# A change to a kernel

A Trainium2 kernel in raw Bass. Each change is traced through the code before it is run; then its result is given, and at the end why.

## The inputs

The reference program's inputs, by name, type and shape:

~~~text
x: float32 [4, 512, 256]
cond_256: float32 [4, 64]
L0_cond_Wqkv: float32 [768, 256]
L0_cond_bqkv: float32 [768]
L0_cond_Wout: float32 [256, 256]
L0_cond_bout: float32 [256]
L0_cond_Wc1: float32 [256, 320]
L0_cond_bc1: float32 [256]
L0_cond_Wc2: float32 [16, 256]
L0_cond_bc2: float32 [16]
L0_cond_We1: float32 [256, 64]
L0_cond_be1: float32 [256]
L0_cond_We2: float32 [256, 256]
L0_cond_be2: float32 [256]
L0_cond_ln_g: float32 [256]
L0_cond_ln_b: float32 [256]
L1_cond_q_right: float32 [4, 64]
L1_cond_spectral_gate: float32 [1, 1, 1, 64]
~~~

## The kernel

This version passes the check below. Parts that the changes do not touch are left out, as marked.

~~~python
from contextlib import ExitStack
import concourse.bass as bass
from concourse import mybir
ALU = mybir.AluOpType
ACT = mybir.ActivationFunctionType
AX_X = mybir.AxisListType.X
F32 = mybir.dt.float32
F32R = mybir.dt.float32r
P = 128
B, S, E = 4, 512, 256
H, HD, CD = 16, 16, 64
KT = E // P
IT = S // P
HG = 4
G = H // HG
GF = HG * HD
VW = 32
# ... lines 18 to 20 left out
SCALE = float(HD) ** -0.5
TERMS = 3
MAX_ROW = TERMS * HD
HALF = P // 2
PAIRS = H // 2
K_LO, Q_LO = 0, 2
# ... lines 27 to 29 left out
RING = 6
# ... lines 31 to 33 left out
    return b, r // GS, s % IT, r % GS // IT
def step_of(b, g, j, pp):
    return PER * b + GS * g + IT * pp + j
# ... lines 37 to 47 stand in the diff
        return range(u, u + FIRST_TILES[s])
    return range(s + LEAD, min(s + LEAD + 1, STEPS))
def smax_of(u):
    b, r = divmod(u, PER)
    return b, r // GS, r % GS // IT, r % IT
JOB_STEP = {"q0": 1 - PER, "k0": 4 - PER, "q1": 9 - PER, "k1": 12 - PER, "v0": 17 - PER, "v1": 20 - PER,
# ... lines 54 to 61 stand in the diff
               B - 2: {"back1": PER + 9, "out0": PER + 12, "out1": PER + 17, "out2": PER + 18, "out3": PER + 20},
               B - 1: {"back0": 22}}
FIRST = ("v0", "v1", "coh0", "coh1")
RANK = ["cond", *(f"max{r}" for r in range(BP)), "tokens0", "tokens1", "tokens2", "tokens3", "back0", "back1", "z",
        "field_pre", "amap0", "amap1", "field_pair", "field_logits", "out0", "out1", "out2", "out3",
        "q0", "k0", "q1", "k1", "v0", "v1", "coh0", "coh1"]
BANK_OF = {("cond", 0): 2, ("k0", 0): 1, ("k1", 0): 1, ("v1", 0): 2, ("coh1", 0): 1,
           ("z", 0): 1, ("field_pre", 0): 1, ("max3", 0): 0, ("amap1", 0): 1, ("field_pair", 0): 1, ("field_logits", 0): 1,
           ("k1", 1): 1, ("v1", 1): 1, ("back1", B - 1): 0}
def with_maxima(b):
    return {"zT": 3, "field": 6} if b == 0 else {"z": 2, "zT": 3, "field": 6}
def job_steps():
    when = {}
    for b in range(B):
        for name, t in {**JOB_STEP, **JOB_STEP_OF.get(b, {})}.items():
            if not (b == 0 and name == "max0") and not (b == B - 1 and name.startswith("out")):
                when[name, b] = PER * b + t
# ... lines 79 to 86 stand in the diff
WIDE = STEPS - LEAD + 2
def job_bank(job):
    name = job[0].rstrip("01234567")
    if name == "max":
        return BANK_OF.get(job, int(job[0][-1]) % 2)
    return BANK_OF.get(job, {"tokens": 2, "back": 1, "out": 1}.get(name, 0))
def job_banks():
    bank, before, last = {}, {}, {0: None, 1: None, 2: None}
    for job in JOB_ORDER:
        k = job_bank(job)
        bank[job], before[job], last[k] = k, last[k], job
# ... lines 98 to 100 left out
def filled_before(job):
    return sum(JOB_BANK[other] == JOB_BANK[job] for other in JOB_ORDER[:JOB_ORDER.index(job)])
def st_pair(s):
    return 1 if s >= WIDE and (s - WIDE) % 2 else 0
def st_before(s):
# ... lines 106 to 112 stand in the diff
RIGHT = [[(1, 0), (1, 1), (1, 2), (1, 3)], [(-1, 1), (1, 0), (-1, 3), (1, 2)],
         [(-1, 2), (1, 3), (1, 0), (-1, 1)], [(-1, 3), (-1, 2), (1, 1), (1, 0)]]
# ... lines 115 to 121 stand in the diff
        def sem(name):
            return ctx.enter_context(nc.semaphore(name))
        w_raw = sb("w_raw", [P, KT, 1024])
# ... lines 125 to 129 left out
        wc2 = sb("wc2", [P, KT, VW])
# ... lines 131 to 133 left out
        col = sb("col", [P, COL_END])
        pe_tab = sb("pe_tab", [P, S])
        ident = sb("ident", [P, P])
        x_tok = sb("x_tok", [P, IT, E])
        x_raw = sb("x_raw", [P, KT, S])
        x_hi = sb("x_hi", [P, 2, KT, S], F32R)
        x_lo = sb("x_lo", [P, 2, KT, S], F32R)
        qk_f = sb("qk_f", [P, 2, S])
        qk_hi = sb("qk_hi", [P, 2, S], F32R)
        qk_lo = sb("qk_lo", [P, 2, S], F32R)
        stack = sb("stack", [P, 2, PAIRS, S], F32R)
        vals = sb("vals", [P, IT, H, VW])
        hT = sb("hT", [P, KT, S])
        zs = sb("zs", [P, P])
        ez = sb("ez", [P, IT, H])
# ... lines 149 to 156 stand in the diff
        o_raw = sb("o_raw", [P, S])
        den = sb("den", [P, IT, HG])
        rden = sb("rden", [P, IT, HG])
# ... lines 160 to 175 left out
        fexp = sb("fexp", [B, S])
# ... lines 177 to 180 left out
        oT = w_raw[:, :, :].rearrange("p k n -> p (k n)").rearrange("p (b k s) -> p b k s", b=2, k=KT)
        second_f, second_hi, second_lo = (t.rearrange("p i e -> p (i e)").rearrange("p (a s) -> p a s", a=2)
                                          for t in (o_tok[:, :, :], x_tok[:, :, :], y[:, 1]))
        second_hi, second_lo = second_hi.bitcast(F32R), second_lo.bitcast(F32R)
        def rows_of(b, n):
# ... lines 186 to 192 stand in the diff
        job_ps = [ctx.enter_context(nc.psum_tensor(f"job_ps{i}", [P, S], F32)) for i in range(2)] + [o_ps]
        def st_banks(s):
            return smax_all[:, 1:3] if st_pair(s) else st_all[:, :, :]
        def direct_bank(pp, side):
            return ((st_all[:, 0], st_all[:, 1]), (o_ps[:, :], st_all[:, 0]))[pp][side]
        def last_out_bank(i):
            return smax_all[:, 0] if i < 2 else job_ps[1][:, :]
        scratch = nc.dram_tensor("qk_scratch", (2, 2, TERMS, P, S), F32, kind="Internal").ap()
        fa_rows = nc.dram_tensor("fa_rows", (B, S), F32, kind="Internal").ap()
        ones_copy = nc.dram_tensor("ones_copy", (1, (PAIRS - GP) * S), F32, kind="Internal").ap()
        ld_col, ld_wqk, ld_wvc, ld_w64, ld_row = map(
# ... lines 204 to 210 stand in the diff
        maxA_filled = sem("maxA_filled")
        w_hi_done, w_lo_done, x_hi_done, x_lo_done = map(sem, ("w_hi_done", "w_lo_done", "x_hi_done", "x_lo_done"))
        dir_filled, dir_hi_done, dir_lo_done = map(sem, ("dir_filled", "dir_hi_done", "dir_lo_done"))
        job_filled = [sem(f"job_filled{i}") for i in range(3)]
        qk_f_done, qk_hi_done, qk_lo_done, qk_written = map(
            sem, ("qk_f_done", "qk_hi_done", "qk_lo_done", "qk_written"))
        stack_loaded = [sem(f"stack_loaded{g}") for g in range(G)]
        ones_filled, warm_set = sem("ones_filled"), sem("warm_set")
        smax_filled, smax_reduced = sem("smax_filled"), sem("smax_reduced")
        max_rows_done, max_loaded = sem("max_rows_done"), sem("max_loaded")
        st_filled, exp_done, av_done, o_raw_done = map(sem, ("st_filled", "exp_done", "av_done", "o_raw_done"))
        v_new_done, v_ready, v_blank = sem("v_new_done"), sem("v_ready"), sem("v_blank")
        v_pairs_done, v_sum_done = sem("v_pairs_done"), sem("v_sum_done")
        h_ready, zs_done, ez_done, coh_done = map(sem, ("h_ready", "zs_done", "ez_done", "coh_done"))
        last_out_filled = sem("last_out_filled")
        norm_step, fvec_done, oT_ready = sem("norm_step"), sem("fvec_done"), sem("oT_ready")
        y_done, out_ready = sem("y_done"), sem("out_ready")
        out_stored = [sem(f"out_stored{n}") for n in range(2)]
        pool_step = sem("pool_step")
        map_spread, amap_done, wf_done = sem("map_spread"), sem("amap_done"), sem("wf_done")
        hE_done, fld_done, fpair_done, frecip_done = map(sem, ("hE_done", "fld_done", "fpair_done", "frecip_done"))
        fdev_done, fsq_done = sem("fdev_done"), sem("fsq_done")
        fpairT_done, fmax_done, fexp_done, fatt_done = map(
            sem, ("fpairT_done", "fmax_done", "fexp_done", "fatt_done"))
        fa_written, fa_loaded = sem("fa_written"), sem("fa_loaded")
        QK = ("q0", "k0", "q1", "k1")
        def read_out(job, b):
# ... lines 238 to 240 left out
            for beside, r in with_maxima(b).items():
                if job == f"max{r}":
                    return {"z": zs_done, "zT": ez_done, "field": fvec_done}[beside], b + 1
            return {
                "v": (v_new_done, 2 * b + n + 1), "max": (max_rows_done, BP * b + n + 1),
                "coh": (h_ready, KT * b + n + 1), "z": (zs_done, b + 1),
                "tokens": (norm_step, 3 * (G * b + n) + 3), "back": (oT_ready, KT * b + n + 1),
                "out": (out_ready, IT * b + n + 1), "cond": (hE_done, 4), "field_pre": (fld_done, 1),
                "amap": (amap_done, n + 1), "field_pair": (fpairT_done, 1), "field_logits": (fexp_done, 1),
            }[job.rstrip("01234567")]
        def job_due(job, b, s):
            return JOB_AT.get((job, b)) == s
# ... lines 253 to 275 stand in the diff
                    sp.wait_ge(dir_filled, 4)
                sp.dma_start(x_raw[:, :, :],
                             xT.rearrange("(k p) (b s) -> b p k s", p=P, b=B)[b]).then_inc(ld_x, 16)
            def load_tokens(b):
                wait(sp, y_done, b)
                sp.dma_start(x_tok[:, :, :], x.rearrange("b (i p) e -> b p i e", p=P)[b]).then_inc(ld_tok, 16)
            def write_hi(b, n, side):
                if b:
                    for g in (2 * n, 2 * n + 1):
                        wait(sp, stack_loaded[g], 32 * (b if g else b - 1))
# ... lines 286 to 290 left out
            def write_lo(b, n, side):
                sp.wait_ge(qk_lo_done, 4 * b + 2 * n + side + 1)
                sp.dma_start(scratch[n, side, K_LO if side else Q_LO],
                             rows_of(b, n)[2][:, side].bitcast(F32)).then_inc(qk_written, 16)
            def read_stack(b, g):
                wait(sp, st_filled, 2 * (PER * (b - 1) + GS * (g + 1)) if b else 0)
                sp.wait_ge(qk_written, 64 * (2 * b + g // 2 + 1))
                for a in range(2):
                    first = g % 2 * HG + 2 * a
                    src = scratch[g // 2].rearrange("a t (r h) s -> (t r) a h s", h=P // HD)
                    sp.dma_start(stack[a * HALF:a * HALF + MAX_ROW, :, 2 * g:2 * g + 2, :].bitcast(F32),
                                 src[:, :, first:first + 2, :]).then_inc(stack_loaded[g], 16)
# ... lines 303 to 312 stand in the diff
            def store(b, half):
                sp.wait_ge(out_ready, IT * b + 2 * half + 2)
                dst = out.rearrange("b (i p) e -> b p i e", p=P)[b]
                sp.dma_start(dst[:, 2 * half:2 * half + 2, :],
                             y[:, b % 2, 2 * half:2 * half + 2, :]).then_inc(out_stored[b % 2], 16)
# ... lines 318 to 329 stand in the diff
                write_lo(0, 1, side)
            load_x(1)
            sp.dma_start(wc2[:, :, :], wc2T.rearrange("(k p) n -> p k n", p=P)).then_inc(ld_wc2, 16)
            load_maxima(1)
            read_stack(0, 2)
            sp.dma_start(we2[:, :, :], we2T.rearrange("(k p) n -> p k n", p=P)).then_inc(ld_we2, 16)
            sp.dma_start(frow[:, :], frows.to_broadcast([B, FROW_END])).then_inc(ld_frow, 16)
            load_maxima(2)
            read_stack(0, 3)
            sp.dma_start(wo[:, :, :], woutT.rearrange("(k p) n -> p k n", p=P)).then_inc(ld_wo, 16)
            sp.dma_start(pe_tab[:, :], pe_table).then_inc(ld_pe, 16)
# ... lines 341 to 405 left out
        def _(pool):
# ... lines 407 to 411 left out
            def w_low(n, c0, c1):
                pool.wait_ge(w_hi_done, n + 1)
                nc.gpsimd.tensor_tensor(w_lo[:, :, c0:c1], w_raw[:, :, c0:c1], w_hi[:, :, c0:c1].bitcast(F32),
                                        ALU.subtract).then_inc(w_lo_done, 1)
# ... lines 416 to 419 left out
            def qk_high(b, n, side):
                qk_f_of, qk_hi_of, _ = rows_of(b, n)
# ... lines 422 to 424 left out
            def qk_low(b, n, side):
# ... lines 426 to 430 left out
                nc.gpsimd.tensor_tensor(qk_lo_of[:, side, :], qk_f_of[:, side, :], qk_hi_of[:, side, :].bitcast(F32),
                                        ALU.subtract).then_inc(qk_lo_done, 1)
            def sum_values(b):
                pool.wait_ge(v_new_done, 2 * (b + 1))
                wait(pool, fvec_done, b)
                nc.gpsimd.tensor_tensor(v_sum[:, :, :], v_new[:, 0:2], v_new[:, 2:4], ALU.add).then_inc(v_pairs_done, 1)
                pool.wait_ge(v_pairs_done, b + 1)
                nc.gpsimd.tensor_tensor(v_sum[:, 0], v_sum[:, 0], v_sum[:, 1], ALU.add).then_inc(v_sum_done, 1)
            def values(b, g):
                pool.wait_ge(v_new_done, 2 * (b + 1))
                wait(pool, av_done, IT * (G * (b - 1) + g + 1) if b else 0)
                src = v_new[:, :, g * GF:(g + 1) * GF].rearrange("p i (h d) -> p i h d", h=HG)
                part = vals[:, :, g * HG:(g + 1) * HG]
                nc.gpsimd.tensor_tensor(part[:, :, :, 0:HD], src, part[:, :, :, HD:HD + 1]
                                        .to_broadcast([P, IT, HG, HD]), ALU.mult).then_inc(v_ready, 1)
# ... lines 446 to 457 left out
            def y_product(b, k):
                if k == 0:
                    wait(pool, out_stored[b % 2], 32 * (b // 2))
                dst, a, s = y_parts(y[:, b % 2], tmp, x_tok[:, :, :], IT)[k]
                chain(nc.gpsimd.tensor_tensor(dst, a, s, ALU.mult))
            def y_sum(b, k):
                ins = nc.gpsimd.tensor_tensor(y[:, b % 2], y[:, b % 2], tmp, ALU.add)
                if k == 3:
                    ins.then_inc(y_done, 1)
                    pool.wait_ge(y_done, b + 1)
                else:
                    chain(ins)
            nc.gpsimd.memset(vals[:, :, :, :], 0.0).then_inc(v_blank, 1)
            chain(nc.gpsimd.memset(n_half[:, :], -0.5))
            chain(nc.gpsimd.memset(n_ones[:, :], 1.0))
# ... lines 473 to 481 stand in the diff
            q_T = c64[:, W64_COND:W64_GATE].rearrange("d (n c) -> d n c", n=2)
            chain(nc.gpsimd.tensor_tensor(n_sq[:, :, :], q_T, q_T, ALU.mult))
            chain(nc.gpsimd.tensor_tensor(n_s2[:, :, :], n_sq[:, :, 0:2], n_sq[:, :, 2:4], ALU.add))
            chain(nc.gpsimd.tensor_tensor(n_ss[:, :], n_s2[:, :, 0], n_s2[:, :, 1], ALU.add))
            chain(nc.gpsimd.tensor_scalar(n_ss[:, :], n_ss[:, :], 1e-8, None, ALU.add))
            chain(nc.gpsimd.tensor_tensor(n_ss[:, :], n_ss[:, :], n_half[:, :], ALU.pow))
            chain(nc.gpsimd.tensor_tensor(n_ss[:, 1:2], n_ss[:, 1:2], c64[:, W64_GATE:W64_GATE + 1], ALU.mult))
            q_in = c64[:, W64_QUAT:W64_SIGN].rearrange("d (n k c) -> d n k c", n=2, k=4)
            signs = c64[:, W64_SIGN:W64_END].rearrange("d (n k c) -> d n k c", n=2, k=4)
            chain(nc.gpsimd.tensor_tensor(quat[:, :, :, :], q_in, signs, ALU.mult))
# ... lines 492 to 502 left out
            pool.wait_ge(ld_ident, 16)
            nc.gpsimd.tensor_tensor(prod[0:CD].rearrange("d c k e -> d (c k) e"),
                                    ident[0:CD, 0:CD].unsqueeze(1).to_broadcast([CD, 16, CD]),
                                    q_map[:, :, :].rearrange("d c k -> d (c k)").unsqueeze(2)
                                    .to_broadcast([CD, 16, CD]), ALU.mult).then_inc(map_spread, 1)
# ... lines 508 to 528 left out
            nc.gpsimd.tensor_scalar(fld[:, 1, :], fld[:, 0, :], fstat[:, 1:2], None, ALU.add).then_inc(fdev_done, 1)
# ... lines 530 to 537 left out
            nc.gpsimd.tensor_tensor(fpair[:, :], pairs[:, :, 0], pairs[:, :, 1], ALU.add).then_inc(fpair_done, 1)
# ... lines 539 to 545 left out
            for b in range(B):
# ... lines 547 to 556 left out
                if b == 0:
                    pool.wait_ge(frecip_done, 1)
                    nc.gpsimd.tensor_scalar(fexp[:, :], fexp[:, :], fstat[:, 7:8], FI, ALU.mult,
                                            ALU.mult).then_inc(fatt_done, 1)
# ... lines 561 to 575 left out
        def _(act):
            def x_high(b):
                for k in range(KT):
                    act.wait_ge(ld_x_first[k], 16)
                nc.scalar.activation(x_hi[:, b % 2], x_raw[:, :, :], ACT.Copy).then_inc(x_hi_done, 2)
            def x_high_half(b, k):
                act.wait_ge(ld_x, 16 * b)
                wait(act, h_ready, KT * (b - 1))
                wait(act, v_new_done, 2 * (b - 1))
                nc.scalar.activation(x_hi[:, b % 2, k], x_raw[:, k], ACT.Copy).then_inc(x_hi_done, 1)
            def w_high(loaded, value, c0, c1):
                act.wait_ge(loaded, value)
# ... lines 588 to 594 stand in the diff
                nc.scalar.activation(rows_of(0, n)[1][:, side, :], ps[:, :], ACT.Identity,
                                     bias=col[:, m:m + 1]).then_inc(qk_hi_done, 1)
                qk_plain(0, n, side)
            def qk_plain(b, n, side):
# ... lines 599 to 601 left out
                m = COL_BQK + 2 * side + n
                nc.scalar.activation(rows_of(b, n)[0][:, side, :], ps, ACT.Identity,
                                     bias=col[:, m:m + 1]).then_inc(qk_f_done, 1)
            def max_row(b, r):
                p = BP * b + r
                if p == 0:
                    act.wait_ge(maxA_filled, 1)
                    ps = st_all[:, 1]
                else:
                    ps = filled(act, f"max{r}", b)
                wait(act, max_loaded, 32 * p)
                nc.scalar.activation(max_rows[:, :], ps[0:2 * IT, 0:P], ACT.Copy, scale=-1.0).then_inc(max_rows_done, 1)
                for beside, at in with_maxima(b).items():
                    if r == at:
                        {"z": coherence_rows, "zT": coherence_exp, "field": field_sums}[beside](b, ps[:, P:2 * P])
            def coherence_hidden(b, blk):
# ... lines 618 to 620 left out
                nc.scalar.activation(hT[:, blk, :], ps[:, :], ACT.Tanh,
                                     bias=percond[:, b, blk:blk + 1]).then_inc(h_ready, 1)
            def coherence_rows(b, ps):
                nc.scalar.activation(zs[:, :], ps, ACT.Identity,
                                     bias=col[:, COL_BC2:COL_BC2 + 1]).then_inc(zs_done, 1)
            def field_sums(b, ps):
                wait(act, oT_ready, KT * b)
                nc.scalar.activation(fvec[:, :], ps[:, 0:KT], ACT.Copy).then_inc(fvec_done, 1)
            def coherence_exp(b, ps):
                wait(act, coh_done, b)
                z4 = ps.rearrange("p (i w) -> p i w", w=VW)
                nc.scalar.activation(ez[:, :, :], z4[:, :, 0:H], ACT.Exp, scale=-1.0).then_inc(ez_done, 1)
            def attention_out(b, g):
                act.wait_ge(av_done, IT * (G * b + g + 1))
                wait(act, norm_step, 3 * (G * b + g))
                nc.scalar.activation(o_raw[:, :], o_ps[:, :], ACT.Copy).then_inc(o_raw_done, 1)
            def map_rows(n):
                ps = filled(act, f"amap{n}", 0)
                nc.scalar.activation(amap[:, 2 * n:2 * n + 2].rearrange("p c k d -> p (c k d)"), ps[:, :],
                                     ACT.Copy).then_inc(amap_done, 1)
            def field_rows():
                ps = filled(act, "field_pre", 0)
                nc.scalar.activation(fld[:, 0, :], ps[0:B, 0:E], ACT.Copy, accum_out=fstat[:, 0:1]).then_inc(fld_done, 1)
# ... lines 644 to 646 left out
            def field_turned():
                ps = filled(act, "field_pair", 0)
                nc.scalar.activation(fpairT[:, :], ps[:, 0:B], ACT.Copy).then_inc(fpairT_done, 1)
# ... lines 650 to 654 left out
            def exponentials(s):
                act.wait_ge(st_filled, 2 * (s + 1))
                if s >= RING:
                    b, g, j, _ = pair_of(s - RING)
                    act.wait_ge(av_done, IT * (G * b + g) + j + 1)
                nc.scalar.activation(probs[:, s % RING].rearrange("p a s -> p (a s)"),
                                     st_banks(s).rearrange("p a s -> p (a s)"), ACT.Exp,
                                     scale=SCALE).then_inc(exp_done, 1)
# ... lines 663 to 688 left out
                        if job_due(f"coh{blk}", b, s):
                            coherence_hidden(b, blk)
# ... lines 691 to 711 stand in the diff
                exponentials(s)
                if s:
# ... lines 714 to 720 left out
                if s == JOB_AT["field_pre", 0] + 3:
                    field_squares()
            attention_out(B - 1, G - 1)
        @block.vector
# ... lines 725 to 734 stand in the diff
                    wait(dve, v_ready, G * b)
                    wait(dve, v_sum_done, b)
                if b == 0:
                    dve.wait_ge(ld_row, 16)
                nc.vector.tensor_tensor(
                    v_new[:, 2 * half:2 * half + 2, :], ps[:, :].rearrange("p (i e) -> p i e", i=2),
                    row[:, ROW_BV:ROW_BV + E].unsqueeze(1).to_broadcast([P, 2, E]), ALU.add).then_inc(v_new_done, 1)
            def coherence(b):
                dve.wait_ge(ez_done, b + 1)
                nc.vector.tensor_scalar(coh[:, :, :], ez[:, :, :], COH_EPS / (1.0 - FI), (1.0 + COH_EPS) / (1.0 - FI),
                                        ALU.mult, ALU.add).then_inc(coh_done, 1)
            def normalise(b, g):
# ... lines 747 to 750 left out
                nc.vector.tensor_tensor(den[:, :, :], t4[:, :, :, HD],
                                        coh[:, :, g * HG:(g + 1) * HG], ALU.mult).then_inc(norm_step, 1)
# ... lines 753 to 755 left out
                nc.vector.tensor_tensor(
                    o_tok[:, :, g * GF:(g + 1) * GF].rearrange("p i (h d) -> p i h d", h=HG),
                    t4[:, :, :, 0:HD], rden[:, :, :].unsqueeze(3).to_broadcast([P, IT, HG, HD]),
                    ALU.mult).then_inc(norm_step, 1)
            def attention_back(b, blk):
# ... lines 761 to 763 left out
                nc.vector.scalar_tensor_tensor(out=oT[:, b % 2, blk, :], in0=fa_now[:, :], scalar=fvec[:, blk:blk + 1],
                                               in1=ps[:, :], op0=ALU.mult, op1=ALU.add).then_inc(oT_ready, 1)
            def output(b, i):
# ... lines 767 to 769 left out
                nc.vector.tensor_tensor(y[:, b % 2, i, :], ps[:, 0:E], y[:, b % 2, i, :], ALU.add).then_inc(out_ready, 1)
            def last_output(half):
# ... lines 772 to 774 left out
                nc.vector.tensor_tensor(dst, last_out_bank(2 * half).rearrange("p (i e) -> p i e", i=2), dst,
                                        ALU.add).then_inc(out_ready, 2)
            def reduce_scores(u):
                b, g, pp, i = smax_of(u)
                for a in range(2):
                    v = 2 * u + a
                    at = a * IT + i
# ... lines 782 to 784 left out
            def condition():
                ps = filled(dve, "cond", 0)
                for blk in range(KT):
                    nc.vector.tensor_scalar(percond[:, :, blk], ps[:, blk * B:(blk + 1) * B],
                                            col[:, COL_BC1 + blk:COL_BC1 + blk + 1], None, ALU.add).then_inc(hE_done, 1)
                    nc.vector.tensor_scalar(hE[:, blk, :], ps[:, (KT + blk) * B:(KT + blk + 1) * B],
                                            col[:, COL_BE1 + blk:COL_BE1 + blk + 1], 0.0,
                                            ALU.add, ALU.max).then_inc(hE_done, 1)
# ... lines 793 to 812 left out
            nc.vector.memset(warm[:, :], 1.0).then_inc(warm_set, 1)
            dve.wait_ge(x_hi_done, 2)
            nc.vector.tensor_tensor(x_lo[:, 0], x_raw[:, :, :], x_hi[:, 0].bitcast(F32),
                                    ALU.subtract).then_inc(x_lo_done, 1)
            dve.wait_ge(ld_col, 16)
            direct_low(0, 0)
            direct_low(0, 1)
            for u in range(IT):
# ... lines 821 to 829 stand in the diff
                    dve.wait_ge(fexp_done, 1)
                    nc.vector.reciprocal(fstat[:, 7:8], fstat[:, 6:7]).then_inc(frecip_done, 1)
                for u in smax_at(s):
# ... lines 833 to 838 left out
        def _(pe):
            def claim(job, b):
                if JOB_BEFORE[job, b] is None:
                    wait(pe, dir_lo_done, 3 if JOB_BANK[job, b] == 2 else 0)
                else:
                    pe.wait_ge(*read_out(*JOB_BEFORE[job, b]))
                return job_ps[JOB_BANK[job, b]], job_filled[JOB_BANK[job, b]]
            def split_product(out_ap, stat, mov, part):
                for n in part:
                    k, a, c = ((0, 0, 0), (1, 0, 0), (0, 0, 1), (1, 0, 1), (0, 1, 0), (1, 1, 0))[n]
                    ins = nc.tensor.matmul(out_ap, stat(a, k), mov(c, k), start=(n == 0), stop=(n == 3 * KT - 1))
# ... lines 850 to 852 left out
            def project(job, b, part=range(3 * KT)):
# ... lines 854 to 864 left out
                if kind == "v":
                    for tile in range(2):
                        i = 2 * n + tile
                        ins = split_product(ps[:, tile * E:(tile + 1) * E],
                                            lambda a, k: xs[a][:, b % 2, k, i * P:(i + 1) * P],
                                            lambda c, k: w[c][:, k, 2 * E:3 * E], part)
                else:
                    c0 = {"q": 0, "k": E, "coh": 3 * E}[kind] + n * P
                    ins = split_product(ps[:, :], lambda a, k: w[a][:, k, c0:c0 + P],
# ... lines 874 to 892 stand in the diff
            def coherence_rows(b, ps):
                pe.wait_ge(h_ready, KT * (b + 1))
                if b == 0:
                    pe.wait_ge(ld_wc2, 16)
                for k in range(KT):
                    for i in range(IT):
                        ins = nc.tensor.matmul(ps[i * VW:(i + 1) * VW, :], wc2[:, k, :], hT[:, k, i * P:(i + 1) * P],
                                               start=(k == 0), stop=(k == KT - 1))
                return ins
# ... lines 902 to 904 left out
            def field_out(b, ps):
                pe.wait_ge(v_sum_done, b + 1)
                for blk in range(KT):
                    ins = nc.tensor.matmul(ps[:, blk:blk + 1], v_sum[:, 0, blk * P:(blk + 1) * P],
                                           vals[:, 0, 0, HD:HD + 1], start=True, stop=True)
                return ins
            def maxima_rows(b, r):
                p = BP * b + r
                if p == 0:
                    pe.wait_ge(dir_lo_done, 2)
                    pe.wait_ge(ld_ident, 16)
# ... lines 916 to 919 left out
                ins = nc.tensor.transpose(ps[0:2 * IT, 0:P], maxima[:, p % 4, :], ident[:, :])
                for beside, at in with_maxima(b).items():
                    if r == at:
                        ins = {"z": coherence_rows, "zT": coherence_turned, "field": field_out}[beside](b, ps[:, P:2 * P])
                ins.then_inc(done, 1)
            def by_tokens(b, g):
                ps, done = claim(f"tokens{g}", b)
                pe.wait_ge(o_raw_done, G * b + g + 1)
                for i in range(IT):
                    ins = nc.tensor.transpose(ps[:, i * P:(i + 1) * P], o_raw[:, i * P:(i + 1) * P], ident[:, :])
                ins.then_inc(done, 1)
            def by_features(b, blk):
                ps, done = claim(f"back{blk}", b)
                pe.wait_ge(norm_step, 3 * (G * b + 2 * blk + 2))
                for i in range(IT):
                    ins = nc.tensor.transpose(ps[:, i * P:(i + 1) * P], o_tok[:, i, blk * P:(blk + 1) * P], ident[:, :])
                ins.then_inc(done, 1)
            def output(b, i):
# ... lines 938 to 941 left out
                for k in range(KT):
                    ins = nc.tensor.matmul(ps[:, 0:E], oT[:, b % 2, k, i * P:(i + 1) * P], wf[:, k, :],
                                           start=(k == 0), stop=(k == KT - 1))
                ins.then_inc(done, 1)
            def last_output(i, k):
# ... lines 947 to 953 left out
                at = i % 2 * E
                ins = nc.tensor.matmul(last_out_bank(i)[:, at:at + E], oT[:, (B - 1) % 2, k, i * P:(i + 1) * P], wf[:, k, :],
# ... lines 956 to 958 left out
            def conditions():
                ps, done = claim("cond", 0)
                pe.wait_ge(ld_w64, 16)
                for n, c0 in enumerate((W64_C1, W64_C1 + P, W64_E1, W64_E1 + P)):
                    ins = nc.tensor.matmul(ps[:, n * B:(n + 1) * B], c64[:, c0:c0 + P], c64[:, W64_COND:W64_COND + B],
                                           start=True, stop=True)
                ins.then_inc(done, 1)
# ... lines 966 to 970 left out
            def field_rows():
# ... lines 972 to 977 left out
                ins = nc.tensor.matmul(ps[0:B, 0:E], n_ones[0:1, 0:B], frow[0:1, FROW_BE2:FROW_BE2 + E], start=False,
# ... lines 979 to 989 left out
            def scores_for_max(u):
                b, g, pp, i = smax_of(u)
                if b == 0 and g == 0:
                    pe.wait_ge(dir_lo_done, 2 * (pp + 1))
                elif u % GS == 0:
                    pe.wait_ge(stack_loaded[g], 32 * (b + 1 if g else b))
                wait(pe, smax_reduced, 2 * u + 2 - SMAX)
                for a in range(2):
                    at = a * HALF
                    nc.tensor.matmul(smax_all[:, (2 * u + a) % SMAX], stack[at:at + MAX_ROW, 0, 2 * g + pp, i * P:(i + 1) * P],
                                     stack[at:at + MAX_ROW, 1, 2 * g + pp, :],
                                     start=True, stop=True).then_inc(smax_filled, 1)
            def scores(s):
                b, g, j, pp = pair_of(s)
                if j == 0:
                    pe.wait_ge(max_loaded, 32 * (s // IT + 1))
                if s == GS:
                    pe.wait_ge(ones_filled, 32)
                wait(pe, exp_done, st_before(s) + 1)
# ... lines 1009 to 1011 left out
                if s == 0:
                    pe.wait_ge(dir_lo_done, 4)
                for a in range(2):
                    at = a * HALF
# ... lines 1016 to 1018 left out
            def weigh_values(n):
                b, g, j = n // (G * IT), n // IT % G, n % IT
                pe.wait_ge(exp_done, step_of(b, g, j, 1) + 1)
                if j == 0:
                    if n == 0:
                        pe.wait_ge(v_blank, 2)
                        pe.wait_ge(*read_out("v1", 0))
                    pe.wait_ge(v_ready, G * b + g + 1)
                    wait(pe, norm_step, 3 * (G * b + g))
                for h in range(HG):
                    a, pp = divmod(h, 2)
                    ins = nc.tensor.matmul(o_ps[h * VW:(h + 1) * VW, :], vals[:, j, HG * g + h, :],
                                           probs[:, step_of(b, g, j, pp) % RING, a, :], start=(j == 0),
                                           stop=(j == IT - 1))
                ins.then_inc(av_done, 1)
            def first_jobs(s):
                for job in ("v0", "v1", "coh0", "coh1"):
                    if job_due(job, 0, s):
                        project(job, 0)
            def small_jobs(s):
# ... lines 1039 to 1047 left out
                        if job_due(f"back{blk}", b, s):
                            by_features(b, blk)
                if job_due("z", 0, s):
# ... lines 1051 to 1058 stand in the diff
                for n in range(2):
                    if job_due(f"amap{n}", 0, s):
                        map_rows(n)
# ... lines 1062 to 1067 left out
                        if job_due(f"out{i}", b, s):
                            output(b, i)
                for b in range(1, B):
# ... lines 1071 to 1115 stand in the diff
            by_tokens(B - 1, G - 1)
            by_features(B - 1, 1)
            for i in range(IT):
                last_output(i, 1)
def kernel(x, cond_256, L0_cond_Wqkv, L0_cond_bqkv, L0_cond_Wout, L0_cond_bout, L0_cond_Wc1, L0_cond_bc1,
           L0_cond_Wc2, L0_cond_bc2, L0_cond_We1, L0_cond_be1, L0_cond_We2, L0_cond_be2, L0_cond_ln_g,
           L0_cond_ln_b, L1_cond_q_right, L1_cond_spectral_gate):
    import numpy as np
# ... lines 1124 to 1128 left out
    zeros = lambda *shape: np.zeros(shape, np.float32)
# ... lines 1130 to 1137 left out
    w64 = np.concatenate([f(L0_cond_We1).T, f(L0_cond_Wc1)[:, E:].T, q_left.T, q_right.T,
                          f(L1_cond_spectral_gate).reshape(CD, 1), parts.reshape(CD, 32), signs.reshape(CD, 32)],
                         axis=1)
    by_part = lambda a: a.reshape(4, P // HD, HD, -1).transpose(0, 2, 1, 3).reshape(2 * E, -1)
    wqkv, bqkv = f(L0_cond_Wqkv), f(L0_cond_bqkv)
    def direct(a):
        a = a[:2 * E].reshape(2, H, HD, -1)
        placed = zeros(2, 2, 2, HALF, a.shape[-1])
        for half in range(2):
# ... lines 1147 to 1170 stand in the diff
    aps = [nc.dram_tensor(name, a.shape, F32, kind="ExternalInput").ap() for name, a in arrays.items()]
    out = nc.dram_tensor("out", (B, S, E), F32, kind="ExternalOutput").ap()
    build(nc, *aps, out)
    return run_bass_kernel_spmd(nc, [arrays], core_ids=[0]).results[0]["out"]
~~~

## The check

Each version is built for the chip and then run in the instruction-level simulator with its race detector on. The run must end, and the outputs must be finite and agree with the reference within bounds. A version can fail by a data race, a semaphore race, a deadlock, NaN or inf, wrong values, a read of memory that it has not written, or a refusal by the build. The simulator fills memory that was never written with NaN and refuses most reads of bytes that still belong to an earlier tile. The race detector takes semaphore waits and drains, with what follows from them, as order. Queue order serves between TensorE's matmuls and transposes, except in the row-tile case below; on another engine it does not order a compute instruction's write after an earlier compute instruction's read, whatever the distance. It also counts as data races, when nothing orders them, two engines on one PSUM bank and 32-partition quadrant, reads included; two matmuls from different row tiles of one tiling mode into one bank and quadrant; and two Pool instructions in which different Q7 cores both read or both write the same 16 partitions, the cores being counted from each operand's start partition. A wait on an engine's compute instruction covers its earlier compute instructions. Most reads of SBUF or PSUM bytes last written under another tensor's name are refused, padding included.

## Change 1, to the kernel above

~~~diff
--- before.py
+++ after.py
@@ -37,11 +37,11 @@
 def av_step(n):
     return GS * (n // IT) + IT + 1 + n % IT
 AHEAD = 6
-FIRST_TILES = (2, 0, 1, 1, 2, 1, 1, 2, 1, 2)
+FIRST_TILES = (1, 1, 0, 1, 1, 2, 1, 2, 1, 2, 1, 2)
 LEAD = AHEAD + sum(FIRST_TILES) - len(FIRST_TILES)
 GP = 2
 BP = G * GP
-TWICE = tuple(s for s, n in enumerate(FIRST_TILES) if n == 2)
+WARM = 4
 def smax_at(s):
     if s < len(FIRST_TILES):
         u = AHEAD + sum(FIRST_TILES[:s])
@@ -54,8 +54,8 @@
             "coh0": 25 - PER, "coh1": 28 - PER, **{f"max{r}": IT * r - 5 for r in range(BP)},
             "tokens0": 11, "tokens1": 19, "tokens2": 27, "tokens3": PER + 3, "back0": 27, "back1": PER + 11,
             "out0": PER + 18, "out1": PER + 26, "out2": PER + 34, "out3": PER + 42}
-JOB_STEP_OF = {0: {"q0": -4, "k0": -3, "q1": -2, "k1": -1, "cond": -1, "v0": 0, "max1": 1, "v1": 1, "coh0": 2,
-                   "coh1": 3, "max2": 5, "z": 5, "amap0": 6, "max3": 8, "amap1": 10, "field_pre": 13,
+JOB_STEP_OF = {0: {"q0": -4, "k0": -3, "q1": -2, "k1": -1, "cond": -1, "v0": 0, "max1": 2, "v1": 1, "coh0": 2,
+                   "coh1": 3, "max2": 6, "z": 5, "amap0": 6, "max3": 9, "amap1": 10, "max4": 12, "field_pre": 13,
                    "field_pair": 21, "field_logits": 24, "back0": 35},
                1: {"q0": 9 - PER, "k0": 12 - PER, "q1": 17 - PER, "k1": 18 - PER, "v0": 20 - PER, "coh0": 25 - PER,
                    "v1": 26 - PER, "coh1": 28 - PER},
@@ -79,8 +79,7 @@
     return when
 JOB_AT = job_steps()
 def job_rank(job):
-    at = JOB_AT[job]
-    return at, at in TWICE and job[0] not in FIRST, RANK.index(job[0])
+    return JOB_AT[job], job[0] not in FIRST or job[1] > 0, RANK.index(job[0])
 JOB_ORDER = sorted(JOB_AT, key=job_rank)
 LAST_OUT = STEPS - GS + 1
 LAST_OUT_STEPS = {LAST_OUT + i: i for i in range(IT)}
@@ -106,7 +105,7 @@
     return s - 2 if s >= WIDE + 1 else s - 1
 ROW_BV, ROW_BOUT, ROW_END = 0, 256, 512
 FROW_BE2, FROW_LNG, FROW_LNB, FROW_END = 0, 256, 512, 768
-COL_BQK, COL_BC1, COL_BE1, COL_LOW, COL_BC2, COL_END = 0, 4, 6, 8, 10, 11
+COL_BQK, COL_BC1, COL_BE1, COL_LOW, COL_BC2, COL_DIR, COL_DIR_LOW, COL_END = 0, 4, 6, 8, 10, 11, 15, 19
 W64_E1, W64_C1, W64_COND, W64_QR, W64_GATE, W64_QUAT, W64_SIGN, W64_END = 0, 256, 512, 516, 520, 521, 553, 585
 LEFT = [[(1, 0), (-1, 1), (-1, 2), (-1, 3)], [(1, 1), (1, 0), (-1, 3), (1, 2)],
         [(1, 2), (1, 3), (1, 0), (-1, 1)], [(1, 3), (-1, 2), (1, 1), (1, 0)]]
@@ -115,7 +114,7 @@
 def wait(eng, sem, value):
     if value > 0:
         eng.wait_ge(sem, value)
-def build(nc, x, xT, wqkvT, wc1T, wdirT, wc2T, we2T, woutT, w64, rows, frows, cols, pe_table, identity, ones, direct_bias, out):
+def build(nc, x, xT, wqkT, wvcT, wdir, wc2T, we2T, woutT, w64, rows, frows, cols, pe_table, identity, ones, out):
     with ExitStack() as ctx:
         def sb(name, shape, dt=F32):
             return ctx.enter_context(nc.sbuf_tensor(name, shape, dt))
@@ -149,8 +148,7 @@
         coh = sb("coh", [P, IT, H])
         maxima = sb("maxima", [P, 4, 2 * IT])
         max_rows = sb("max_rows", [2 * IT, P], F32R)
-        warm = sb("warm", [1, S])
-        dbias = sb("dbias", [1, 2 * E])
+        warm = sb("warm", [P, E])
         probs = sb("probs", [P, RING, 2, S])
         v_new = sb("v_new", [P, IT, E])
         v_sum = sb("v_sum", [P, 2, E])
@@ -186,7 +184,7 @@
             if (b, n) == (0, 1):
                 return second_f, second_hi, second_lo
             return qk_f[:, :, :], qk_hi[:, :, :], qk_lo[:, :, :]
-        w_dir = y[:, 0].rearrange("p i e -> p (i e)").rearrange("p (k m) -> p k m", k=KT)
+        w_dir = y[:, 0].rearrange("p i e -> p (i e)").rearrange("p (n a k m) -> p n a k m", n=2, a=2, k=KT)
         smax_all = ctx.enter_context(nc.psum_tensor("smax_ps", [P, SMAX, S], F32))
         st_all = ctx.enter_context(nc.psum_tensor("st_ps", [P, 2, S], F32))
         o_ps = ctx.enter_context(nc.psum_tensor("o_ps", [P, S], F32))
@@ -204,7 +202,7 @@
             sem, ("ld_col", "ld_wqk", "ld_wvc", "ld_w64", "ld_row"))
         ld_frow = sem("ld_frow")
         ld_we2, ld_wc2, ld_ident, ld_pe, ld_wo = map(sem, ("ld_we2", "ld_wc2", "ld_ident", "ld_pe", "ld_wo"))
-        ld_ones, ld_dbias = sem("ld_ones"), sem("ld_dbias")
+        ld_ones = sem("ld_ones")
         ld_wdir = [sem(f"ld_wdir{pp}") for pp in range(2)]
         ld_x, ld_tok = sem("ld_x"), sem("ld_tok")
         ld_x_first = [sem(f"ld_x_first{k}") for k in range(KT)]
@@ -253,23 +251,28 @@
         def filled(eng, job, b):
             eng.wait_ge(job_filled[JOB_BANK[job, b]], filled_before((job, b)) + 1)
             return job_ps[JOB_BANK[job, b]]
+        def maxima_to_stack(eng, p):
+            for a in range(2):
+                at = a * HALF + MAX_ROW
+                eng.dma_start(stack[at:at + 1, 0, p % BP, :].bitcast(F32).rearrange("o (i p) -> o i p", p=P),
+                              max_rows[a * IT:(a + 1) * IT, :].bitcast(F32)).then_inc(max_loaded, 16)
         block = ctx.enter_context(nc.Block())
         @block.sync
         def _(sp):
-            wdir = wdirT.rearrange("(k p) n -> p k n", p=P)
-            qk_w = wqkvT.rearrange("(k p) n -> p k n", p=P)
-            sp.dma_start(dbias[:, :], direct_bias).then_inc(ld_dbias, 16)
-            sp.dma_start(w_dir[:, :, 0:E], wdir[:, :, 0:E]).then_inc(ld_wdir[0], 16)
+            sp.dma_start(w_dir[:, 0], wdir[0]).then_inc(ld_wdir[0], 16)
             sp.dma_start(col[:, :], cols).then_inc(ld_col, 16)
-            sp.wait_ge(ld_x_first[0], 16)
-            sp.dma_start(w_dir[:, :, E:2 * E], wdir[:, :, E:2 * E]).then_inc(ld_wdir[1], 16)
+            sp.dma_start(w_dir[:, 1], wdir[1]).then_inc(ld_wdir[1], 16)
+            sp.dma_start(ident[:, :], identity).then_inc(ld_ident, 16)
             sp.dma_start(ones_copy, ones).then_inc(ld_ones, 16)
-            sp.dma_start(ident[:, :], identity).then_inc(ld_ident, 16)
-            sp.dma_start(w_raw[:, :, 2 * E:3 * E], qk_w[:, :, 2 * E:3 * E]).then_inc(ld_wvc, 16)
-            sp.dma_start(w_raw[:, :, 3 * E:4 * E],
-                         wc1T[0:E, :].rearrange("(k p) n -> p k n", p=P)).then_inc(ld_wvc, 16)
+            sp.dma_start(w_raw[:, :, 2 * E:4 * E],
+                         wvcT.rearrange("(k p) n -> p k n", p=P)).then_inc(ld_wvc, 16)
             sp.dma_start(c64[:, :], w64).then_inc(ld_w64, 16)
             sp.dma_start(row[:, :], rows.to_broadcast([P, ROW_END])).then_inc(ld_row, 16)
+            sp.wait_ge(ld_ones, 16)
+            for a in range(2):
+                at = a * HALF + MAX_ROW
+                sp.dma_start(stack[at:at + 1, 1, GP:PAIRS].bitcast(F32),
+                             ones_copy.rearrange("o (n s) -> o n s", s=S)).then_inc(ones_filled, 16)
             def load_x(b):
                 wait(sp, x_lo_done, b)
                 if b == 1:
@@ -303,10 +306,7 @@
             def load_maxima(p):
                 sp.wait_ge(max_rows_done, p + 1)
                 wait(sp, st_filled, 2 * IT * (p - BP + 1))
-                for a in range(2):
-                    at = a * HALF + MAX_ROW
-                    sp.dma_start(stack[at:at + 1, 0, p % BP, :].bitcast(F32).rearrange("o (i p) -> o i p", p=P),
-                                 max_rows[a * IT:(a + 1) * IT, :].bitcast(F32)).then_inc(max_loaded, 16)
+                maxima_to_stack(sp, p)
             def load_field(b):
                 wait(sp, oT_ready, KT * b)
                 sp.dma_start(fa_now[:, :], fa_rows[b:b + 1].to_broadcast([P, S])).then_inc(fa_loaded, 16)
@@ -318,12 +318,6 @@
             for side in range(2):
                 write_hi(0, 0, side)
                 write_lo(0, 0, side)
-            load_maxima(0)
-            sp.wait_ge(ld_ones, 16)
-            for a in range(2):
-                at = a * HALF + MAX_ROW
-                sp.dma_start(stack[at:at + 1, 1, GP:PAIRS].bitcast(F32),
-                             ones_copy.rearrange("o (n s) -> o n s", s=S)).then_inc(ones_filled, 16)
             read_stack(0, 1)
             for side in range(2):
                 write_hi(0, 1, side)
@@ -473,9 +467,9 @@
             pool.wait_ge(v_blank, 1)
             nc.gpsimd.memset(vals[:, :, :, HD:HD + 1], 1.0).then_inc(v_blank, 1)
             w_low(0, 0, 2 * E)
+            w_low(1, 2 * E, 4 * E)
             qk_low(0, 0, 0)
             qk_low(0, 0, 1)
-            w_low(1, 2 * E, 4 * E)
             qk_low(0, 1, 0)
             qk_low(0, 1, 1)
             pool.wait_ge(ld_w64, 16)
@@ -588,7 +582,10 @@
                 nc.scalar.activation(w_hi[:, :, c0:c1], w_raw[:, :, c0:c1], ACT.Copy).then_inc(w_hi_done, 1)
             def direct_high(pp, side):
                 act.wait_ge(dir_filled, 2 * pp + side + 1)
-                nc.scalar.activation(stack[:, side, pp, :], direct_bank(pp, side), ACT.Copy).then_inc(dir_hi_done, 1)
+                n = 2 * pp + side
+                nc.scalar.activation(stack[:, side, pp, :], direct_bank(pp, side), ACT.Identity,
+                                     scale=col[:, COL_LOW + side:COL_LOW + side + 1],
+                                     bias=col[:, COL_DIR_LOW + n:COL_DIR_LOW + n + 1]).then_inc(dir_hi_done, 1)
             def qk_first(n, side):
                 ps = filled(act, QK[2 * n + side], 0)
                 m = COL_BQK + 2 * side + n
@@ -691,21 +688,22 @@
             for k in range(KT):
                 act.dma_start(x_raw[:, k, :], xT.rearrange("(k p) (b s) -> b k p s", p=P, b=B)[0, k]
                               ).then_inc(ld_x_first[k], 16)
-            act.dma_start(w_raw[:, :, 0:2 * E], wqkvT.rearrange("(k p) n -> p k n", p=P)[:, :, 0:2 * E]
-                          ).then_inc(ld_wqk, 16)
+            act.dma_start(w_raw[:, :, 0:2 * E], wqkT.rearrange("(k p) n -> p k n", p=P)).then_inc(ld_wqk, 16)
             act.wait_ge(warm_set, 1)
-            nc.scalar.activation(zs[0:1, 0:1], warm[:, 0:1], ACT.Exp)
+            nc.scalar.activation(zs[0:1, 0:1], warm[0:1, 0:1], ACT.Exp)
             x_high(0)
+            act.wait_ge(ld_col, 16)
             direct_high(0, 0)
+            direct_high(0, 1)
             w_high(ld_wqk, 16, 0, 2 * E)
-            act.wait_ge(ld_col, 16)
-            direct_high(0, 1)
+            direct_high(1, 0)
+            w_high(ld_wvc, 16, 2 * E, 4 * E)
+            direct_high(1, 1)
             qk_first(0, 0)
-            w_high(ld_wvc, 32, 2 * E, 4 * E)
+            max_row(0, 0)
+            act.wait_ge(max_rows_done, 1)
+            maxima_to_stack(act, 0)
             qk_first(0, 1)
-            direct_high(1, 0)
-            max_row(0, 0)
-            direct_high(1, 1)
             qk_first(1, 0)
             qk_first(1, 1)
             for s in range(STEPS):
@@ -725,10 +723,12 @@
         def _(dve):
             def direct_low(pp, side):
                 ps = direct_bank(pp, side)
-                dve.wait_ge(dir_hi_done, 2 * pp + side + 1)
-                nc.vector.scalar_tensor_tensor(out=stack[:, side, pp, :], in0=stack[:, side, pp, :].bitcast(F32),
-                                               scalar=col[:, COL_LOW + side:COL_LOW + side + 1], in1=ps,
-                                               op0=ALU.mult, op1=ALU.add).then_inc(dir_lo_done, 1)
+                n = 2 * pp + side
+                dve.wait_ge(dir_hi_done, n + 1)
+                nc.vector.scalar_tensor_tensor(out=stack[:, side, pp, :], in0=ps,
+                                               scalar=col[:, COL_DIR + n:COL_DIR + n + 1],
+                                               in1=stack[:, side, pp, :].bitcast(F32),
+                                               op0=ALU.add, op1=ALU.subtract).then_inc(dir_lo_done, 1)
             def values(b, half):
                 ps = filled(dve, f"v{half}", b)
                 if half == 0:
@@ -821,9 +821,9 @@
                 reduce_scores(u)
             direct_low(1, 0)
             direct_low(1, 1)
-            condition()
             for u in range(IT, AHEAD):
                 reduce_scores(u)
+            condition()
             for s in range(STEPS):
                 read_jobs(s - 1)
                 if s == JOB_AT["field_logits", 0] + 2:
@@ -874,19 +874,13 @@
                                         lambda c, k: xs[c][:, b % 2, k, :], part)
                 if part[-1] == 3 * KT - 1:
                     ins.then_inc(done, 1)
-            def direct_bias_rows(pp, side):
-                if pp == side == 0:
-                    pe.wait_ge(ld_dbias, 16)
-                    pe.wait_ge(warm_set, 1)
-                c0 = (2 * pp + side) * P
-                nc.tensor.matmul(direct_bank(pp, side), dbias[:, c0:c0 + P], warm[:, :], start=True, stop=False)
             def direct(pp, side, k):
                 if k == 0:
                     pe.wait_ge(ld_wdir[pp], 16)
+                    wait(pe, dir_lo_done, 1 if pp and side else 0)
                 if pp == side == 0:
                     pe.wait_ge(ld_x_first[k], 16)
-                c0 = (2 * pp + side) * P
-                ins = nc.tensor.matmul(direct_bank(pp, side), w_dir[:, k, c0:c0 + P], x_raw[:, k, :], start=False,
+                ins = nc.tensor.matmul(direct_bank(pp, side), w_dir[:, pp, side, k], x_raw[:, k, :], start=(k == 0),
                                        stop=(k == KT - 1))
                 if k == KT - 1:
                     ins.then_inc(dir_filled, 1)
@@ -1051,8 +1045,7 @@
                     ps, done = claim("z", 0)
                     coherence_rows(0, ps[:, 0:P]).then_inc(done, 1)
             def jobs(s):
-                if s not in TWICE:
-                    first_jobs(s)
+                first_jobs(s)
                 small_jobs(s)
                 if job_due("field_pre", 0, s):
                     field_rows()
@@ -1071,45 +1064,40 @@
                     for job in QK + ("v0", "v1", "coh0", "coh1"):
                         if job_due(job, b, s):
                             project(job, b)
-            direct_bias_rows(0, 0)
-            direct_bias_rows(0, 1)
+            pe.wait_ge(warm_set, 1)
+            for _ in range(WARM):
+                nc.tensor.matmul(o_ps[:, 0:E], warm[:, 0:P], warm[:, :], start=True, stop=True)
             direct(0, 0, 0)
             direct(0, 0, 1)
             direct(0, 1, 0)
             direct(0, 1, 1)
+            direct(1, 0, 0)
+            direct(1, 0, 1)
+            scores_for_max(0)
+            direct(1, 1, 0)
+            scores_for_max(1)
+            direct(1, 1, 1)
+            scores_for_max(2)
             project("q0", 0, range(2 * KT))
-            direct_bias_rows(1, 0)
-            scores_for_max(0)
-            direct(1, 0, 0)
+            scores_for_max(3)
             project("q0", 0, range(2 * KT, 3 * KT))
-            scores_for_max(1)
             project("k0", 0)
-            scores_for_max(2)
-            direct(1, 0, 1)
-            scores_for_max(3)
-            pe.wait_ge(dir_lo_done, 1)
-            direct_bias_rows(1, 1)
-            direct(1, 1, 0)
             maxima_rows(0, 0)
-            direct(1, 1, 1)
-            conditions()
             project("q1", 0)
             scores_for_max(4)
             project("k1", 0)
             scores_for_max(5)
+            conditions()
             for s in range(STEPS):
                 scores(s)
-                if s in TWICE:
-                    scores_for_max(smax_at(s)[0])
-                    first_jobs(s)
-                    scores_for_max(smax_at(s)[1])
-                else:
-                    for u in smax_at(s):
-                        scores_for_max(u)
+                for u in smax_at(s)[:1]:
+                    scores_for_max(u)
                 for n in range(B * G * IT):
                     if av_step(n) == s:
                         weigh_values(n)
                 jobs(s)
+                for u in smax_at(s)[1:]:
+                    scores_for_max(u)
                 if s in LAST_OUT_STEPS:
                     last_output(LAST_OUT_STEPS[s], 0)
             weigh_values(B * G * IT - 1)
@@ -1147,24 +1135,25 @@
             for t in range(TERMS):
                 for pp in range(2):
                     placed[pp, :, half, t * HD:(t + 1) * HD] = a[:, 2 * half + pp]
-        return placed.reshape(2 * E, -1)
+        return placed.reshape(2, 2, P, -1)
     direct_bias = direct(bqkv).reshape(2, 2, 2, HALF)
     direct_bias[:, 1, :, MAX_ROW] = 1.0
-    low = zeros(2, 2, HALF)
-    low[0, :, Q_LO * HD:(Q_LO + 1) * HD] = low[1, :, K_LO * HD:(K_LO + 1) * HD] = -1.0
-    low = low.reshape(2, P)
+    is_low = zeros(2, 2, HALF)
+    is_low[0, :, Q_LO * HD:(Q_LO + 1) * HD] = is_low[1, :, K_LO * HD:(K_LO + 1) * HD] = 1.0
+    low_bias = np.where(is_low > 0, direct_bias, np.float32(0)).reshape(4, P)
+    direct_bias, low = direct_bias.reshape(4, P), is_low.reshape(2, P)
     rows = np.concatenate([bqkv[2 * E:], f(L0_cond_bout)])[None, :]
     frows = np.concatenate([f(L0_cond_be2), f(L0_cond_ln_g), f(L0_cond_ln_b)])[None, :]
     bc2, wc2 = zeros(IT, VW), zeros(VW, E)
     bc2[:, :H], wc2[:H] = f(L0_cond_bc2), f(L0_cond_Wc2)
     cols = np.concatenate([by_part(bqkv[:2 * E]).reshape(4, P), f(L0_cond_bc1).reshape(2, P),
-                           f(L0_cond_be1).reshape(2, P), low, bc2.reshape(1, P)]).T
+                           f(L0_cond_be1).reshape(2, P), low, bc2.reshape(1, P), direct_bias, low_bias]).T
     arrays = {
         "x": f(x), "xT": f(x).reshape(B * S, E).T,
-        "wqkvT": np.concatenate([by_part(wqkv[:2 * E]), wqkv[2 * E:]]).T, "wc1T": f(L0_cond_Wc1).T,
-        "wdirT": direct(wqkv).T, "wc2T": wc2.T, "we2T": f(L0_cond_We2).T, "woutT": f(L0_cond_Wout).T, "w64": w64,
+        "wqkT": by_part(wqkv[:2 * E]).T, "wvcT": np.concatenate([wqkv[2 * E:], f(L0_cond_Wc1)[:, :E]]).T,
+        "wdir": direct(wqkv).reshape(2, 2, P, KT, P).transpose(0, 4, 1, 3, 2), "wc2T": wc2.T, "we2T": f(L0_cond_We2).T, "woutT": f(L0_cond_Wout).T, "w64": w64,
         "rows": rows, "frows": frows, "cols": cols, "pe_table": table, "identity": np.eye(P, dtype=np.float32),
-        "ones": np.ones((1, (PAIRS - GP) * S), np.float32), "direct_bias": direct_bias.reshape(1, 2 * E),
+        "ones": np.ones((1, (PAIRS - GP) * S), np.float32),
     }
     arrays = {name: np.ascontiguousarray(a) for name, a in arrays.items()}
     nc = bacc.Bacc("TRN2", target_bir_lowering=False, num_devices=1)
~~~

### Trace

1. Hunks in order.
- FIRST_TILES gets 12 entries, TWICE goes, and WARM=4 arrives.
- Batch 0 jobs: max1 1→2, max2 5→6, max3 8→9, max4 11→12.
- job_rank has a new key.
- COL_DIR and COL_DIR_LOW are new columns.
- build has new inputs. dbias goes and warm becomes [P,E].
- w_dir is viewed as n,a,k,m. ld_dbias goes.
- maxima_to_stack is shared by SP and ACT. SP's start-up loads are reordered, and the ones go to `stack` earlier.
- Pool: w_low(1) moves ahead of qk_low.
- ACT: direct_high applies scale and bias, and its start-up is reordered.
- DVE: direct_low becomes add then subtract, and condition() moves after the reductions.
- PE: bias matmuls go, warm matmuls write o_ps, start-up is reordered, and the second maximum tile comes after jobs(s).
- Host: arrays are repacked.

2. Host packing. `direct(wqkv)` is (2,2,P,E). The reshape to (pp,side,m,k,p) with transpose(0,4,1,3,2) gives (pp,p,side,k,m), and `wdir[0]` fits `w_dir[:, 0]` = [P,2,2,128]. The view holds 2·2·2·128 = 1024 = IT·E. Dictionary order x, xT, wqkT, wvcT, wdir, ..., identity, ones matches the signature. Column counts are 4+2+2+2+1+4+4 = 19, so COL_DIR=11, COL_DIR_LOW=15 and COL_END=19 hold. wvcT puts V in columns 2E..3E and Wc1[:, :E] in 3E..4E. One DMA makes 16 on ld_wvc, matching `w_high(ld_wvc, 16, ...)`.

3. Arithmetic of the direct path. On a low row ACT writes round(1·ps+b), and DVE writes (ps+b) minus that: the residue. On another row ACT writes 0·ps+0 and DVE writes ps+b. Row MAX_ROW has zero weights and bias 1.0, giving 1.0 on side 1. DVE has one PSUM input, with the pointer scalar and in1 in SBUF, all starting at partition 0, so the operands are legal. `act.wait_ge(ld_col, 16)` precedes direct_high(0,0), and DVE also waits for ld_col before direct_low.

4. Warm-up. `nc.vector.memset(warm[:, :], 1.0)` covers [P,E], and PE waits for warm_set. Four matmuls write o_ps[:,0:E]. direct(1,0,0) with start=True follows on PE, and the Trainium skill's TensorE page states that matmuls start and complete in program order. Nobody reads o_ps in between.

5. PSUM reuse at start-up. direct(1,1,0) overwrites st_all[:,0] after dir_lo_done≥1. direct_low(0,0) waited for direct_high(0,0), so both readers are covered. maxima_rows(0,0) writes st_all[:,1] after dir_lo_done≥2. conditions claims o_ps after dir_lo_done≥3. scores(0) needs dir_lo_done≥4 and max_loaded≥32, the latter proving that max_row(0,0) has read st_all[:,1].

6. Is there a cycle at start-up? PE scores_for_max(0) needs dir_lo_done 2, which needs only dir_filled 2. ACT direct_high(1,1) needs dir_filled 4, issued by PE after scores 0 and 1. u=1 needs smax_reduced≥1, which DVE supplies before direct_low(1,0). ACT's max_row(0,0) sits before qk_first(0,1), and PE issues maxima_rows(0,0) right after k0, before k1 claims k0's bank. Pool's w_low(1) needs w_hi_done 2, issued by ACT before qk_first(0,0). No cycle here.

7. DMA counts. ACT issues +32 on max_loaded for p=0. SP's load_maxima(1) waits for max_rows_done≥2, and max_row(0,1) itself waited for max_loaded≥32, so the increments are ordered. The early ones DMA writes only pairs 2..7, side 1, rows 48 and 112. read_stack stops at MAX_ROW rows and the direct path writes pairs 0 and 1, so they are disjoint.

8. Tiles by step: s0 u6; s1 u7; s2 none; s3 u8; s4 u9; s5 u10,11; s6 u12; s7 u13,14; s8 u15; s9 u16,17; s10 u18; s11 u19,20; s12 u21. LEAD = 6+15−12 = 9, so s12 continues at 21. max1 needs u≤7 at s2, max2 u≤11 at s6, max3 u≤15 at s9, max4 u≤19 at s12. All are issued earlier. max5 at 15 needs u≤23, issued at s14.

9. Now the moved steps against the banks. At s=6 there are max2 (2%2 = bank 0) and amap0 (default bank 0). Formerly these were at 5 and 6. At s=9 there are max3 (BANK_OF gives 0) and batch 1's q0, at 32+9−32 = 9, also bank 0. Formerly max3 was at 8. Ordering: the middle key is True for all four, and RANK puts max2 before amap0 and max3 before q0. PE's small_jobs, then map_rows and project, appear to follow that order.

10. What must happen between them? claim("amap0",0) executes `pe.wait_ge(*read_out(*JOB_BEFORE[job, b]))`, that is max_rows_done≥3, which ACT's max_row(0,2) raises. PE stands inside jobs(6) until then, before scores(7). Where is max_row(0,2) in ACT's stream? The loop prints `exponentials(s)` and then `if s:`, with the body left out. exponentials(7) waits for st_filled≥16, which scores(7) raises. If job reads belong to the previous step, ACT reads max2 after exponentials(7), and PE and ACT wait on each other.

11. Printed evidence on that delay. DVE calls `read_jobs(s - 1)`. DVE takes the reciprocal at field_logits+2, one step after a delayed ACT read at +1. The guard `if s:` fits a call for s−1, which at s=0 would reach k1 at step −1. The call itself is not printed. If ACT reads at step s itself, PE only stalls and goes on.

12. Does the earlier printed schedule contain such a pair? Batch 1 max0 at 27 is bank 0 beside tokens2 in bank 2. max4 at 43 is bank 0 beside back1 in bank 1. max2 at 35 is bank 0 beside back0 in bank 1. Batch 2's q0, k0, q1 and k1 at 33, 36, 41 and 44 miss the maxima. None is found on one bank in one step, so the new pairs ask for something not exercised before.

13. Second tile after jobs(s): DVE reads jobs(s−1) first, then reduces u of step s. At the two-tile steps 5, 7, 9 and 11, the s=9 claim of q0 depends on ACT, not DVE. smax_reduced waits are met in order. Nothing further is found.

14. Weighing. Arithmetic, packing, start-up order and semaphore counts close. The open place is the same-bank pair at s=6, repeated at s=9. With a one-step delayed ACT read it is certain to lock on every schedule, first at amap0's claim. The delay is strongly suggested but not printed. The forecast is a deadlock, with moderate confidence.

Verdict before the run: it deadlocks (chance of passing: 40 in 100).

### Result

The version passed the check.

## Why change 1 passed

A near version deadlocked:

~~~text
DeadlockException: Deadlock detected!
simulate(): machine quiescent with 29 timeline(s) still parked — deadlock:
  core 0 I-1389: parked on SemWait { wait: SyncWait { sync_type: semaphore, id: 128, ant_name: Some("job_filled2"), wait_mode: sem_ge_imm, wait_value: Some(1), wait_reg: None }, receive_overhead_ns: 7 }
  core 0 I-2182: parked on SemWait { wait: SyncWait { sync_type: semaphore, id: 140, ant_name: Some("smax_reduced"), wait_mode: sem_ge_imm, wait_value: Some(9), wait_reg: None }, receive_overhead_ns: 29 }
[cut]
~~~

From that version to this one:

~~~diff
--- before.py
+++ after.py
@@ -822,7 +822,7 @@
             direct_low(1, 0)
             direct_low(1, 1)
-            condition()
             for u in range(IT, AHEAD):
                 reduce_scores(u)
+            condition()
             for s in range(STEPS):
                 read_jobs(s - 1)
~~~

The riskiest place is DVE's start-up order. PE now runs `scores_for_max(4)`, `project("k1", 0)`, `scores_for_max(5)` and only then `conditions()`. Its tile 5 executes `wait(pe, smax_reduced, 2 * u + 2 - SMAX)`. The message's value 9 at u=5 gives SMAX = 3, which also fits the eight banks: 3 + 2 + 1 + 2. Tiles 0 to 3 supply eight reductions, so the ninth must come from `reduce_scores(4)`.

In this version `for u in range(IT, AHEAD): reduce_scores(u)` stands before `condition()`, so the ninth arrives, PE reaches `conditions()`, and DVE's wait for the filled bank is met.

The near version had `condition()` first. I-1389, likely DVE, is parked on job_filled2 ≥ 1, which `conditions()` alone would raise first. I-2182, likely PE at tile 5, is parked on smax_reduced ≥ 9, which only DVE could raise after `condition()`. Each engine's program order closes the cycle, and no timing opens it. The rule comes from the code and the message. The kernel before the change had `condition()` early too, but its PE issued `conditions()` before `scores_for_max(4)`, which protected it.

On a chip. No chip run of this version is shown, and a pass in the simulator leaves that open.

The trace in hindsight. Steps 10 and 14 went wrong. Step 10's "If job reads belong to the previous step, ACT reads max2 after exponentials(7)" takes for granted that max2 is among those reads, and step 11 supported its premise by carrying DVE's `read_jobs(s - 1)` over to ACT. The reciprocal two steps after field_logits is DVE's own placement and does not date ACT's read. Step 11 admitted the call was not printed, yet step 14 called the delay "strongly suggested". The pass rules out such a delay for ACT's read of max2: with it, PE at amap0's claim and ACT at `exponentials(7)` would have locked on every schedule.

Step 6 declared "No cycle here" without visiting the pair `conditions()` and `condition()`, though step 1 had listed the move. Putting u=5 into `2 * u + 2 - SMAX`, with three banks left for smax_ps, gives 9 against eight reductions from tiles 0 to 3. That shows why the later `conditions()` on PE needs the later `condition()` on DVE. The tile table in step 8 recounts correctly. Steps 9 and 14 missed a third pair of the same kind: max4 of batch 0, moved to step 12, and batch 1's k0, at 32+12−32 = 12, are both in bank 0.

To carry over. When a producer call is moved later in one engine's start-up, work out every semaphore value awaited before it and check that the consumer engine supplies each one that depends on it before it blocks on that producer. Do not carry one engine's read delay over to another whose call is not shown.
